# Causal multi-head attention and sign-weight feed-forward layer with layer normalisation

A Trainium2 kernel in raw Bass, and a series of changes to it. Each change is traced through the code, then its result is given.

The kernel walks one list of slotted work items, made by `plan()`, on every engine queue; each queue picks the items it has work for, in the same order. For each of 8 steps (4 head groups by 2 batches) the tensor engine projects queries and keys, the scalar and Pool engines split them into high and low parts in `parts`, and the sync queue copies these into `stack`. The `max` units give row maxima, which enter `stack` as two shift rows; 48 score pieces per step then pass through `Exp` into a 12-slot ring `probs`, and `pv` and `sum` blocks consume them. The `norm` items divide by the sums, and a tail does the output projection, layer normalisation and feed-forward part. Semaphores counted per step and per piece order the engines.

## The inputs

The reference program's inputs, by name, type and shape:

~~~text
L0_attn_x: float32 [2, 1024, 512]
L0_attn_w_qkv: float32 [1536, 512]
L0_attn_b_qkv: float32 [1536]
L0_attn_w_out: float32 [512, 512]
L0_attn_b_out: float32 [512]
L0_ffn_up_weight: float32 [2048, 512]
L0_ffn_down_weight: float32 [512, 2048]
L0_ffn_up_scale: float32 [2048]
L0_ffn_down_scale: float32 [512]
L0_ffn_output_scale: float32 [1]
~~~

## The kernel

This version passes the check below. Parts that the changes do not touch are left out, as marked.

~~~python
import numpy as np
import concourse.bass as bass
from concourse import mybir
from contextlib import ExitStack
FP32 = mybir.dt.float32
FP32R = mybir.dt.float32r
BF16 = mybir.dt.bfloat16
ALU = mybir.AluOpType
ACT = mybir.ActivationFunctionType
AXIS_X = mybir.AxisListType.X
P = 128
BATCH, SEQ, D, HEADS, FF = 2, 1024, 512, 16, 2048
HD = D // HEADS
TOKENS = BATCH * SEQ
DC = D // P
GROUPS = D // P
GH = P // HD
HALF = 512
QT = SEQ // P
STEPS = BATCH * GROUPS
SCALE = float(HD) ** -0.5
NEG = -3.0e38
EPS = 1e-5
PIECES = [(f, j, h) for f in range(2) for j in range(4 * (f + 1)) for h in range(GH)]
NP = len(PIECES)
RING = 12
DIAG = [n for n, (f, j, h) in enumerate(PIECES) if j >= 4 * f]
ND = len(DIAG)
BLOCKS = [11.5, 11.5, 18.5, 18.5, 27.0, 27.0, 34.5, 34.5, 42.5, 42.5, 50.5, 50.5]
UNITS = [(h, i, c) for f in range(2) for h in range(GH) for i in range(4 * f, 4 * f + 4) for c in range(f + 1)]
NU = len(UNITS)
NU0 = 4 * GH
NB = 4
PROJ = [(0, 0), (1, 0), (0, 1), (1, 1)]
PARTS = [(0, 0), (1, 0), (0, 1)]
VT = TOKENS // P
VSTAGE = 3
NJOBS = 18
CH = TOKENS // HALF
TT = HALF // P
HM = FF // P
FIRST_UP = NP * STEPS + 4
def wait(eng, sem, value):
    if value > 0:
        eng.wait_ge(sem, value)
def piece_cols(n):
    f, j, _ = PIECES[n]
    lo = max(HALF * f, P * j)
    return lo, HALF * (f + 1) - lo, lo - HALF * f
def plan():
    todo = []
    def put(slot, what, s=0, n=0):
        todo.append((slot, len(todo), (what, s, n)))
    for n in range(8):
        put(-200, "x", 0, n)
    for c in range(DC):
        put(-200, "w_low", 0, c)
    for c in range(DC):
        put(-195, "wv", 0, c)
    for k in range(NB):
        for m in range(12):
            put(-190 + 10 * k, "proj", 0, 12 * k + m)
        put(-190 + 10 * k, "spill", 0, k)
        put(-190 + 10 * k, "stack", 0, k)
    for n in range(8):
        put(-155, "x", 1, n)
    put(-155, "ones", 0)
    lone = 4
    for j in range(VT):
        for q in range(4):
            put(-150 + 4 * j + q, "v", j, q)
            if j >= lone:
                u = 4 * (j - lone) + q
                put(-150 + 4 * j + q, "max", 0, u)
                if u == NU0 + 1:
                    put(-150 + 4 * j + q, "shift", 0, 0)
        put(-150 + 4 * j + 3, "vout", j)
    put(-85, "ones", 1)
    put(-85, "row_max", 0, 1)
    for k in range(NB):
        for m in range(12):
            put(-84 + 10 * k + 0.5 * m, "proj", 1, 12 * k + m)
        put(-84 + 10 * k + 6, "spill", 1, k)
        put(-84 + 10 * k + 9, "stack", 1, k)
    put(-82, "shift", 0, 1)
    put(-60, "v_rows", 0)
    for s in range(STEPS):
        t = NP * s
        for n in range(NP):
            put(t + n, "score", s, n)
        for g, at in enumerate(BLOCKS):
            put(t + at, "pv", s, g)
            put(t + at, "sum", s, g)
        for q in range(4):
            put(t + 20 + 1.5 * q, "norm", s, q)
            put(t + NP + (3.4 + 0.2 * q if s == STEPS - 1 else 4.2 + 1.5 * q), "norm", s, 4 + q)
        if s + 1 < STEPS:
            slots = [0.7 * u for u in range(5)] + [5 + 1.5 * u for u in range(4)] + [10.5 + 0.7 * u for u in range(7)]
            slots += [17 + 0.7 * u for u in range(4)] + [20.7 + 1.5 * u for u in range(4)]
            slots += [26 + 0.8 * u for u in range(24)]
            for u, at in enumerate(slots):
                put(t + at, "max", s + 1, u)
            put(t + 18.2, "shift", s + 1, 0)
            put(t + 45, "row_max", s + 1, 1)
            put(t + 47.5, "shift", s + 1, 1)
            put(t + 17, "v_rows", s + 1)
        if s + 2 < STEPS:
            for k in range(NB):
                for m in range(12):
                    put(t + 0.5 + 11.5 * k + m * 0.75, "proj", s + 2, 12 * k + m)
                put(t + 0.5 + 11.5 * k + 9, "spill", s + 2, k)
                put(t + (17, 33, 47.9, 47.9)[k], "stack", s + 2, k)
    for g in range(1, GROUPS):
        at = -45 if g == 1 else NP * (2 * g - 3) + 44.5
        put(at, "w_high", g)
        for c in range(DC):
            put(at, "w_low", g, c)
    for k in range(NJOBS):
        at = NP * 6 + 4 + 4 * k
        put(at, "job", 0, k)
        put(at + 7.5, "sign", 0, k)
    last = NP * (STEPS - 1)
    put(last + 1, "fetch", 0)
    for i in range(4):
# ... lines 125 to 127 left out
        put(last + 23 + 5 * i, "y", 0, i)
        put(last + NP + 1, "norm1", 0, i)
        put(last + NP + 1, "turn", 0, i)
    put(last + NP + 0.5, "std1", 0)
# ... lines 132 to 148 left out
def build(nc, x_rows, x_cols, w_qk, w_v, b_qk, b_v, w_out, b_out, up_w, down_w, up_s, down_s, out_s, out):
    top = ExitStack()
    with top:
        def sem(name):
            return top.enter_context(nc.semaphore(name))
        def sb(ctx, name, shape, dt, side=None):
            return ctx.enter_context(nc.sbuf_tensor(name, shape, dt, side=side))
        def pb(name):
            return top.enter_context(nc.psum_tensor(name, [P, HALF], FP32))
        heads_dram = nc.dram_tensor("heads_t", [GROUPS, P, TOKENS], FP32, kind="Internal").ap()
        v_dram = nc.dram_tensor("v_all", [GROUPS, BATCH, P, QT, P], FP32, kind="Internal").ap()
# ... lines 160 to 293 left out
        def proj_bank(s, k):
            return ps_score[0] if s < 2 and k % 2 else ps_proj
        def hidden_used(eng, steps):
            if steps > 0 and steps % HM:
                eng.wait_ge(s_dn, steps - steps // HM)
            elif steps > 0:
                eng.wait_ge(s_dt, TT * (steps // HM))
        def x_piece(b, n):
            f, c = n // DC, n % DC
            p = 8 * b + n
            return c, b * SEQ + f * HALF, p, probs[:, p % RING, :]
        todo = plan()
        block = top.enter_context(nc.Block())
        @block.sync
        def _(sp):
            def load_x(b, n):
                c, t0, p, dst = x_piece(b, n)
                if p >= RING:
                    sp.wait_ge(s_xh, p - RING + 1)
                    sp.wait_ge(s_xl[0], p - RING + 1)
                sp.dma_start(dst, x_cols[c * P:(c + 1) * P, t0:t0 + HALF]).then_inc(s_x[p % RING], 16)
            def load_w(g):
                if g:
                    sp.wait_ge(s_wl, DC * g)
                sp.dma_start(w_raw[:, :, :, :], w_qk[g]).then_inc(s_wd, 16)
            load_w(0)
            sp.wait_ge(s_wd, 16)
            for n in range(4, 8):
                load_x(0, n)
            sp.dma_start(bias_sb[:, :, :], b_qk).then_inc(s_bias, 16)
            for n in range(4):
                sp.wait_ge(s_x[n], 16)
            sp.dma_start(wv_raw[:, :, :], w_v).then_inc(s_wvd, 16)
            for n in range(8):
                load_x(1, n)
            sp.dma_start(v_bias[:, :], b_v.partition_broadcast(P)).then_inc(s_bv, 16)
            load_w(1)
            for what, s, n in todo:
                if what == "v_rows":
                    for i in range(VSTAGE):
                        sp.wait_ge(s_vs[i], 16 * len([j for j in range(QT * (s % 2 + 1)) if j % VSTAGE == i]))
                    wait(sp, s_pv, NP * (s - 1))
                    sp.dma_start(v_rows[:, s % 2, :, :], v_dram[s // 2, s % 2]).then_inc(s_vl[s % 2], 16)
                if what == "w_low" and n == DC - 1 and 0 < s < GROUPS - 1:
                    load_w(s + 1)
                if what == "stack":
                    sp.wait_ge(s_qk, NB * s + n + 1)
                    sp.wait_ge(s_lo, NB * s + n + 1)
                    if s == 1 and n == 0:
                        sp.wait_ge(s_vp, VT)
                        sp.wait_ge(s_ve, VT)
                        for i in range(VSTAGE):
                            sp.wait_ge(s_vs[i], 16 * len(range(i, VT, VSTAGE)))
                    wait(sp, s_score, NP * (s - 2) + (16, 32, NP, NP)[n])
                    t, f = PROJ[n]
                    for h in range(GH):
                        for quad, part in enumerate(((2, 2, 3), (0, 1, 0))[t]):
                            sp.dma_start(stack[s % 2][quad * HD:(quad + 1) * HD, 1 - t, f, h, :].bitcast(FP32),
                                         parts[h * HD:(h + 1) * HD, part, f * HALF:(f + 1) * HALF]
                                         .bitcast(FP32)).then_inc(s_stack[n], 16)
                if what == "shift":
                    sp.wait_ge(s_mh, 2 * s + n + 1)
                    sp.wait_ge(s_ml, 2 * s + n + 1)
                    for r, part in ((96, shift_h), (97, shift_l)):
                        sp.dma_start(stack[s % 2][r:r + 1, 1, n, :, :].rearrange("a h (i q) -> a (h i) q", q=P)
                                     .bitcast(FP32), part[:, n, :].bitcast(FP32)).then_inc(s_md[n], 16)
                if what == "norm" and n % 4 == 3:
                    f = n // 4
                    sp.wait_ge(s_norm, QT * s + n + 1)
                    t0 = (s % 2) * SEQ + f * HALF
                    sp.dma_start(heads_dram[s // 2, :, t0:t0 + HALF], heads_sb[:, f, :]).then_inc(s_st[f], 16)
                if what == "job":
                    if n == 0:
                        sp.wait_ge(s_proj, NB * STEPS)
                        sp.dma_start(b_out_sb[:, :], b_out.partition_broadcast(P)).then_inc(s_c2, 16)
                        sp.dma_start(gain[:, :], down_s.partition_broadcast(P)).then_inc(s_c2, 16)
                        sp.dma_start(gain_one[:, :], out_s.partition_broadcast(P)).then_inc(s_c2, 16)
                        sp.dma_start(up_scale[:, :], up_s).then_inc(s_c2, 16)
                    wait(sp, s_sign, n - 1)
# ... lines 373 to 379 left out
                if what == "fetch":
                    f, b = s % 2, s // 2
                    sp.wait_ge(s_st[f], 16 * (2 * (GROUPS - 1) + b + 1))
                    if s == 0:
                        sp.wait_ge(s_score, NP * (STEPS - 1))
                        sp.wait_ge(s_unit, NU * (STEPS - 1))
                    wait(sp, s_hh, DC * s)
                    wait(sp, s_hlo, DC * s)
# ... lines 388 to 398 left out
        def _(pool):
            nc.gpsimd.memset(causal[:, :], 0.0).then_inc(s_const, 1)
            nc.gpsimd.memset(ident[:, :], 0.0).then_inc(s_const, 1)
            nc.gpsimd.memset(ones[:, :], 1.0).then_inc(s_const, 1)
            nc.gpsimd.memset(maxes[:, :, :], NEG).then_inc(s_const, 1)
            nc.gpsimd.memset(eps[:, :], EPS).then_inc(s_const, 1)
            pool.wait_ge(s_const, 5)
            nc.gpsimd.affine_select(out=causal[:, HALF - P:], in_=causal[:, HALF - P:], compare_op=ALU.is_ge, fill=NEG,
                                    base=0, pattern=[[-1, P]], channel_multiplier=1).then_inc(s_const, 1)
            nc.gpsimd.affine_select(out=ident[:, :], in_=ident[:, :], compare_op=ALU.not_equal, fill=1.0, base=0,
                                    pattern=[[-1, P]], channel_multiplier=1).then_inc(s_const, 1)
            for what, s, n in todo:
                if what == "x" and s == 1:
                    c, t0, p, src = x_piece(1, n)
                    pool.wait_ge(s_xh, p + 1)
                    nc.gpsimd.tensor_tensor(xs[1][:, c, t0:t0 + HALF], src, xs[0][:, c, t0:t0 + HALF].bitcast(FP32),
                                            ALU.subtract).then_inc(s_xl[1], 1)
                if what == "w_low":
                    pool.wait_ge(s_wh, s + 1)
                    nc.gpsimd.tensor_tensor(ws[1][:, n, :, :], w_raw[:, n, :, :], ws[0][:, n, :, :].bitcast(FP32),
                                            ALU.subtract).then_inc(s_wl, 1)
                if what == "wv":
                    pool.wait_ge(s_wvh, n + 1)
                    nc.gpsimd.tensor_tensor(wv[1][:, n, :], wv_raw[:, n, :], wv[0][:, n, :].bitcast(FP32),
                                            ALU.subtract).then_inc(s_wvl, 1)
                if what == "ones":
                    if s == 1:
                        pool.wait_ge(s_vp, VT)
                        pool.wait_ge(s_ve, VT)
                        for i in range(VSTAGE):
                            pool.wait_ge(s_vs[i], 16 * len(range(i, VT, VSTAGE)))
                    pool.wait_ge(s_wl, DC)
                    pool.wait_ge(s_lo, NB)
                    pool.wait_ge(s_xl[1], 8)
                    pool.wait_ge(s_wvl, DC)
                    if s == 1:
                        pool.wait_ge(s_one, 1)
                    nc.gpsimd.memset(stack[s][96:98, 0, :, :].bitcast(FP32), 1.0).then_inc(s_one, 1)
                    pool.wait_ge(s_one, s + 1)
                if what == "spill":
                    t, f = PROJ[n]
                    pool.wait_ge(s_qk, NB * s + n + 1)
                    nc.gpsimd.tensor_tensor(parts[:, 3 - 2 * t, f * HALF:(f + 1) * HALF], qk_full[:, :],
                                            parts[:, 2 - 2 * t, f * HALF:(f + 1) * HALF].bitcast(FP32),
                                            ALU.subtract).then_inc(s_lo, 1)
                if what == "score" and n in DIAG:
                    pool.wait_ge(s_exp, NP * s + n + 1)
                    tile = probs[:, n % RING, 0:P]
                    nc.gpsimd.affine_select(out=tile, in_=tile, compare_op=ALU.is_ge, fill=0.0, base=0,
                                            pattern=[[1, P]], channel_multiplier=-1).then_inc(s_mask, 1)
                if what == "sign" and n < 2:
                    pool.wait_ge(s_sign, n + 1)
                    nc.gpsimd.tensor_tensor(wo[1][:, 2 * n:2 * n + 2, :].rearrange("p c e -> p (c e)"), raw[:, n, :],
                                            wo[0][:, 2 * n:2 * n + 2, :].rearrange("p c e -> p (c e)").bitcast(FP32),
                                            ALU.subtract).then_inc(s_wol, 1)
                if what == "bias":
                    if s == 0 and n == 0:
                        pool.wait_ge(s_c2, 64)
                    pool.wait_ge(s_xt[n], 16 * (s + 1))
                    nc.gpsimd.tensor_tensor(x_tile[:, n, :], x_tile[:, n, :], b_out_sb[:, :],
                                            ALU.add).then_inc(s_xb, 1)
                if what == "up":
                    pool.wait_ge(s_hdh, HM * s + n + 1)
                    hidden_used(pool, HM * s + n - 2)
                    nc.gpsimd.tensor_tensor(hid[1][:, (HM * s + n) % 3, :], hid_raw[:, n % 2, :],
                                            hid[0][:, (HM * s + n) % 3, :].bitcast(FP32), ALU.subtract).then_inc(s_hdl, 1)
        @block.scalar
        def _(act):
            for n in range(4):
                c, t0, p, dst = x_piece(0, n)
                act.dma_start(dst, x_cols[c * P:(c + 1) * P, t0:t0 + HALF]).then_inc(s_x[p], 16)
            for what, s, n in todo:
                if what == "x":
                    c, t0, p, src = x_piece(s, n)
                    act.wait_ge(s_x[p % RING], 16 * (p // RING + 1))
                    nc.scalar.activation(xs[0][:, c, t0:t0 + HALF], src, ACT.Copy).then_inc(s_xh, 1)
                if what == "vout":
                    act.wait_ge(s_ve, s + 1)
                    act.dma_start(v_dram[:, s // QT, :, s % QT, :].rearrange("g p e -> p g e"),
                                 v_stage[:, s % VSTAGE, :].rearrange("p (g e) -> p g e", g=GROUPS)).then_inc(s_vs[s % VSTAGE], 16)
                if what == "wv":
                    if n == 0:
                        act.wait_ge(s_wvd, 16)
                    nc.scalar.activation(wv[0][:, n, :], wv_raw[:, n, :], ACT.Copy).then_inc(s_wvh, 1)
                if what == "spill":
                    t, f = PROJ[n]
                    bank = proj_bank(s, n)
                    bias = bias_sb[:, s // 2, t:t + 1]
                    if s == 0 and n == 0:
                        act.wait_ge(s_bias, 16)
                    act.wait_ge(s_proj, NB * s + n + 1)
                    wait(act, s_lo, NB * s + n)
                    wait(act, s_stack[n], 192 * s)
                    nc.scalar.activation(qk_full[:, :], bank[:, :], ACT.Identity, bias=bias)
                    nc.scalar.activation(parts[:, 2 - 2 * t, f * HALF:(f + 1) * HALF], bank[:, :], ACT.Identity,
                                         bias=bias).then_inc(s_qk, 1)
                if what == "shift":
                    wait(act, s_md[n], 32 * s)
                    act.wait_ge(s_mt, 2 * s + n + 1)
                    nc.scalar.activation(shift_h[:, n, :], ps_turn[0:NU0, 0:P], ACT.Copy,
                                         scale=-1.0).then_inc(s_mh, 1)
                if what == "score":
                    _, width, _ = piece_cols(n)
                    off = P if width == P else 0
                    if s == 0 and n == 0:
                        act.wait_ge(s_xl[0], 8)
                        act.wait_ge(s_xl[1], 8)
                    act.wait_ge(s_score, NP * s + n + 1)
                    wait(act, s_pv, NP * s + n - RING + 1)
                    nc.scalar.activation(probs[:, n % RING, 0:width], ps_score[n % 2][:, off:off + width],
                                         ACT.Exp, scale=SCALE).then_inc(s_exp, 1)
                if what == "sign":
                    act.wait_ge(s_raw[n % 2], 16 * (n // 2 + 1))
                    src = raw[:, n % 2, :]
                    if n < 2:
                        nc.scalar.activation(wo[0][:, 2 * n:2 * n + 2, :].rearrange("p c e -> p (c e)"), src,
                                             ACT.Copy).then_inc(s_sign, 1)
                    elif n < 10:
                        nc.scalar.activation(up_sb[:, 2 * (n - 2):2 * (n - 1), :, :].rearrange("p m c e -> p (m c e)"),
                                             src, ACT.Sign).then_inc(s_sign, 1)
                    else:
                        if n == 10:
                            for k in range(NB):
                                act.wait_ge(s_stack[k], 192 * STEPS)
                            act.wait_ge(s_lo, NB * STEPS)
                        nc.scalar.activation(down_sb[:, 2 * (n - 10):2 * (n - 9), :].rearrange("p m e -> p (m e)"),
                                             src, ACT.Sign).then_inc(s_sign, 1)
                if what == "split":
                    if n == 0:
                        act.wait_ge(s_hl, 16 * (s + 1))
                        wait(act, s_up, HM * (s - 1))
                        if s == 1:
                            act.wait_ge(s_score, NP * STEPS)
                    nc.scalar.activation(turned[s % 2][0][:, n, :], heads_raw[:, n, :], ACT.Copy).then_inc(s_hh, 1)
                if what == "std1":
                    act.wait_ge(s_mom, TT)
                    nc.scalar.activation(std1[:, :], mom1[:, :, 1], ACT.Sqrt, bias=eps[:, :]).then_inc(s_sq1, TT)
                if what == "ln1":
                    act.wait_ge(s_mom, TT * s + n + 1)
                    nc.scalar.activation(std1[:, n:n + 1], mom1[:, n, 1:2], ACT.Sqrt, bias=eps[:, :]).then_inc(s_sq1, 1)
                if what == "turn":
                    act.wait_ge(s_tt, TT * s + n + 1)
                    nc.scalar.activation(turned[s % 2][0][:, :, n * P:(n + 1) * P],
                                         ps_turn2[:, :].rearrange("p (c q) -> p c q", c=DC),
                                         ACT.Copy).then_inc(s_th, 1)
                if what == "up":
                    if s == 0 and n == 0:
                        act.wait_ge(s_c2, 64)
                        act.wait_ge(s_score, NP * STEPS)
                    act.wait_ge(s_up, HM * s + n + 1)
                    wait(act, s_hdl, HM * s + n - 1)
                    nc.scalar.activation(hid_raw[:, n % 2, :], ps_up[n % 2][:, :], ACT.Relu,
                                         scale=up_scale[:, n:n + 1]).then_inc(s_hr, 1)
                if what == "ln2":
                    act.wait_ge(s_mom2, TT * s + n + 1)
                    nc.scalar.activation(std2[:, :], mom2[:, 1:2], ACT.Sqrt, bias=eps[:, :]).then_inc(s_sq2, 1)
        @block.vector
        def _(dve):
            dve.wait_ge(s_wd, 16)
            nc.vector.tensor_copy(ws[0][:, :, :, :], w_raw[:, :, :, :]).then_inc(s_wh, 1)
            bn = 0
            rs = 0
            for what, s, n in todo:
                if what == "x" and s == 0:
                    c, t0, p, src = x_piece(0, n)
                    dve.wait_ge(s_xh, p + 1)
                    nc.vector.tensor_tensor(xs[1][:, c, t0:t0 + HALF], src, xs[0][:, c, t0:t0 + HALF].bitcast(FP32),
                                            ALU.subtract).then_inc(s_xl[0], 1)
                if what == "vout":
                    if s == 0:
                        dve.wait_ge(s_bv, 16)
                    dve.wait_ge(s_vp, s + 1)
                    wait(dve, s_vs[s % VSTAGE], 16 * (s // VSTAGE))
                    nc.vector.tensor_tensor(v_stage[:, s % VSTAGE, :], v_bank[s % 3][:, :], v_bias[:, :],
                                            ALU.add).then_inc(s_ve, 1)
                if what == "w_high":
                    dve.wait_ge(s_wd, 16 * (s + 1))
                    dve.wait_ge(s_proj, 2 * NB * s)
                    nc.vector.tensor_copy(ws[0][:, :, :, :], w_raw[:, :, :, :]).then_inc(s_wh, 1)
                if what == "max":
# ... lines 579 to 582 left out
                    if n == 0 or n == NU0:
                        wait(dve, s_mt, 2 * s + n // NU0 - 1)
                    dve.wait_ge(s_unit, NU * s + n + 1)
                    if c == i // 4:
# ... lines 587 to 593 left out
                if what == "row_max":
                    dve.wait_ge(s_max, NU * (s + 1))
                    wait(dve, s_mt, 2 * s)
                    nc.vector.tensor_tensor(row_max[:, :], maxes[:, 0, NU0:], maxes[:, 1, NU0:], ALU.max).then_inc(s_mc, 1)
                if what == "shift":
                    wait(dve, s_md[n], 32 * s)
# ... lines 600 to 603 left out
                if what == "norm":
                    f, q = n // 4, n % 4
                    cols = slice(q * P, (q + 1) * P)
                    dve.wait_ge(s_pv, NP * s + (NP if f else 4 * GH))
                    if q == 0:
                        wait(dve, s_norm, QT * s + n)
                        wait(dve, s_st[f], 16 * s)
                    nc.vector.reciprocal(heads_sb[:, f, cols], ps_sum[:, cols]).then_inc(s_rc, 1)
                    dve.wait_ge(s_rc, QT * s + n + 1)
                    nc.vector.tensor_tensor(heads_sb[:, f, cols], ps_heads[:, cols], heads_sb[:, f, cols],
                                            ALU.mult).then_inc(s_norm, 1)
# ... lines 615 to 633 left out
                if what == "ln1":
                    if n == 0 and s == 1:
                        dve.wait_ge(s_pv, NP * STEPS)
                    dve.wait_ge(s_sq1, TT * s + n + 1)
                    nc.vector.reciprocal(rstd1[:, n:n + 1], std1[:, n:n + 1]).then_inc(s_rs, 1)
# ... lines 639 to 680 left out
        def _(pe):
            for what, s, n in todo:
                if what == "proj":
# ... lines 684 to 694 left out
                    if s < 2 and t == 0 and xp == 1:
                        pe.wait_ge(s_xl[b], DC * f + c + 1)
                    if m == 0:
                        wait(pe, s_qk, NB * s + k - (s < 2))
                    mm = nc.tensor.matmul(proj_bank(s, k)[:, :], ws[wp][:, c, t, :], xs[xp][:, c, t0:t0 + HALF],
                                          start=(m == 0), stop=(m == 11))
                    if m == 11:
                        mm.then_inc(s_proj, 1)
                if what == "v":
                    j = s
                    b, f = j // QT, j % QT // 4
                    for m in range(3 * n, 3 * n + 3):
                        (wp, xp), c = ((0, 0), (0, 1), (1, 0))[m // DC], m % DC
                        if m == 0:
                            wait(pe, s_ve, j - 2)
                        if j % 4 == 0 and m < DC:
                            pe.wait_ge(s_xh, 8 * b + DC * f + c + 1)
                        if j % 4 == 0 and xp == 1:
                            pe.wait_ge(s_xl[b], DC * f + c + 1)
                        if j == 0 and m < DC:
                            pe.wait_ge(s_wvh, c + 1)
                        if j == 0 and wp == 1:
                            pe.wait_ge(s_wvl, c + 1)
                        mm = nc.tensor.matmul(v_bank[j % 3][:, :], xs[xp][:, c, j * P:(j + 1) * P], wv[wp][:, c, :],
                                              start=(m == 0), stop=(m == 11))
                    if n == 3:
                        mm.then_inc(s_vp, 1)
                if what == "max":
                    h, i, c = UNITS[n]
                    width = P * (i % 4 + 1) if c == i // 4 else HALF
                    f = i // 4
                    if n == 0 or n == NU0:
                        pe.wait_ge(s_stack[2 * f], 192 * (s + 1))
                        pe.wait_ge(s_stack[2 * f + 1], 192 * (s + 1))
                    if n % 3 == 0:
                        wait(pe, s_ml, 2 * s + (n > NU0))
                    wait(pe, s_max, NU * s + n - 2)
                    nc.tensor.matmul(ps_unit[n % 3][:, 0:width], stack[s % 2][0:96, 1, f, h, i % 4 * P:(i % 4 + 1) * P],
                                     stack[s % 2][0:96, 0, c, h, 0:width], start=True, stop=True).then_inc(s_unit, 1)
                if what == "shift":
                    if s == 0 and n == 0:
                        pe.wait_ge(s_const, 7)
                    if n == 0:
                        pe.wait_ge(s_max, NU * s + NU0)
                    else:
                        pe.wait_ge(s_mc, s + 1)
                    nc.tensor.transpose(ps_turn[0:NU0, 0:P], row_max[:, :] if n else maxes[:, 0, 0:NU0],
                                        ident[:, :]).then_inc(s_mt, 1)
                if what == "score":
                    f, j, h = PIECES[n]
                    lo, width, _ = piece_cols(n)
                    off = P if width == P else 0
                    if n == 0:
                        pe.wait_ge(s_md[0], 32 * (s + 1))
                        if s < 2:
                            pe.wait_ge(s_one, s + 1)
                        if s == 0:
                            pe.wait_ge(s_qk, 2 * NB)
                            pe.wait_ge(s_ve, VT)
                    if n == 4 * GH:
                        pe.wait_ge(s_md[1], 32 * (s + 1))
                    wait(pe, s_exp, NP * s + n - 1)
                    nc.tensor.matmul(ps_score[n % 2][:, 0:width + off],
                                     stack[s % 2][0:98, 0, j // 4, h, j % 4 * P:(j % 4 + 1) * P],
                                     stack[s % 2][0:98, 1, f, h, lo - off - HALF * f:lo + width - HALF * f],
                                     start=True, stop=True).then_inc(s_score, 1)
                if what in ("pv", "sum"):
                    f, j, _ = PIECES[GH * n]
                    _, width, at = piece_cols(GH * n)
                    if what == "pv" and j == 0:
                        wait(pe, s_norm, QT * s + 4 * f)
                        if f == 0:
                            pe.wait_ge(s_vl[s % 2], 16 * (s // 2 + 1))
                    for h in range(GH):
# ... lines 769 to 777 left out
                        else:
                            pe.wait_ge(s_exp, NP * s + k + 1)
                        nc.tensor.matmul(ps_heads[rows, at:at + width], v_rows[:, s % 2, j, rows],
                                         probs[:, k % RING, 0:width], **args)
                if what == "attn":
                    if n == 0:
                        pe.wait_ge(s_hlo, DC * (s + 1))
                        if s == 0:
                            pe.wait_ge(s_ml, 2 * STEPS)
                            pe.wait_ge(s_sign, 2)
                            pe.wait_ge(s_wol, 2)
# ... lines 789 to 794 left out
                if what == "turn":
                    pe.wait_ge(s_h1, TT * s + n + 1)
                    wait(pe, s_tl, TT * s + n)
                    if s == 0 and n == 0:
                        pe.wait_ge(s_max, NU * STEPS)
                    for c in range(DC):
                        mm = nc.tensor.transpose(ps_turn2[:, c * P:(c + 1) * P], h1[s % 2][:, n, c * P:(c + 1) * P],
                                                 ident[:, :])
                    mm.then_inc(s_tt, 1)
                if what == "up":
                    if n == 0:
                        pe.wait_ge(s_tl, TT * (s + 1))
                        if s == 0:
                            pe.wait_ge(s_sign, NJOBS)
                            pe.wait_ge(s_max, NU * STEPS)
                    wait(pe, s_hr, HM * s + n - 1)
                    for m in range(2 * DC):
# ... lines 812 to 815 left out
                if what == "down":
                    pe.wait_ge(s_hdl, HM * s + n + 1)
                    if s == 0 and n == 0:
                        pe.wait_ge(s_exp, NP * STEPS)
                        pe.wait_ge(s_norm, QT * STEPS)
                    for i in range(TT):
                        if n == 0:
# ... lines 823 to 833 left out
def kernel(L0_attn_x, L0_attn_w_qkv, L0_attn_b_qkv, L0_attn_w_out, L0_attn_b_out, L0_ffn_up_weight,
# ... lines 835 to 857 left out
    args = [nc.dram_tensor(name, a.shape, FP32, kind="ExternalInput").ap() for name, a in arrays.items()]
    out = nc.dram_tensor("out", (TOKENS, D), FP32, kind="ExternalOutput").ap()
# ... lines 860 to 863 left out
~~~

## The check

Each version is built for the chip and then run in the instruction-level simulator with its race detector on. The run must end, and the outputs must be finite and agree with the reference within bounds. A version can fail by a data race (a PSUM bank conflict among them), a semaphore race, a deadlock, NaN or inf, wrong values, a read of memory that it has not written, or a refusal by the build. The simulator fills memory that was never written with NaN and refuses most reads of bytes that still belong to an earlier tile.

## Change 1, to the kernel above

This one passes the check and is taken as given; some later changes start from it.

~~~diff
--- before.py
+++ after.py
@@ -26,7 +26,7 @@
 RING = 12
 DIAG = [n for n, (f, j, h) in enumerate(PIECES) if j >= 4 * f]
 ND = len(DIAG)
-BLOCKS = [11.5, 11.5, 18.5, 18.5, 27.0, 27.0, 34.5, 34.5, 42.5, 42.5, 50.5, 50.5]
+BLOCKS = [10.5, 12.5, 15.5, 18.5, 26.5, 28.5, 31.5, 35.5, 39.5, 43.5, 47.5, 50.5]
 UNITS = [(h, i, c) for f in range(2) for h in range(GH) for i in range(4 * f, 4 * f + 4) for c in range(f + 1)]
 NU = len(UNITS)
 NU0 = 4 * GH
@@ -55,16 +55,16 @@
         put(-200, "x", 0, n)
     for c in range(DC):
         put(-200, "w_low", 0, c)
-    for c in range(DC):
-        put(-195, "wv", 0, c)
+    put(-200, "ones", 0)
     for k in range(NB):
         for m in range(12):
             put(-190 + 10 * k, "proj", 0, 12 * k + m)
         put(-190 + 10 * k, "spill", 0, k)
-        put(-190 + 10 * k, "stack", 0, k)
+        put(-155, "stack", 0, k)
+    for c in range(DC):
+        put(-170 + 1, "wv", 0, c)
     for n in range(8):
         put(-155, "x", 1, n)
-    put(-155, "ones", 0)
     lone = 4
     for j in range(VT):
         for q in range(4):
@@ -317,18 +317,19 @@
                     sp.wait_ge(s_wl, DC * g)
                 sp.dma_start(w_raw[:, :, :, :], w_qk[g]).then_inc(s_wd, 16)
             load_w(0)
-            sp.wait_ge(s_wd, 16)
             for n in range(4, 8):
                 load_x(0, n)
             sp.dma_start(bias_sb[:, :, :], b_qk).then_inc(s_bias, 16)
-            for n in range(4):
-                sp.wait_ge(s_x[n], 16)
             sp.dma_start(wv_raw[:, :, :], w_v).then_inc(s_wvd, 16)
+            sp.dma_start(v_bias[:, :], b_v.partition_broadcast(P)).then_inc(s_bv, 16)
             for n in range(8):
                 load_x(1, n)
-            sp.dma_start(v_bias[:, :], b_v.partition_broadcast(P)).then_inc(s_bv, 16)
             load_w(1)
             for what, s, n in todo:
+                if what == "vout":
+                    sp.wait_ge(s_ve, s + 1)
+                    sp.dma_start(v_dram[:, s // QT, :, s % QT, :].rearrange("g p e -> p g e"),
+                                 v_stage[:, s % VSTAGE, :].rearrange("p (g e) -> p g e", g=GROUPS)).then_inc(s_vs[s % VSTAGE], 16)
                 if what == "v_rows":
                     for i in range(VSTAGE):
                         sp.wait_ge(s_vs[i], 16 * len([j for j in range(QT * (s % 2 + 1)) if j % VSTAGE == i]))
@@ -428,11 +429,10 @@
                         for i in range(VSTAGE):
                             pool.wait_ge(s_vs[i], 16 * len(range(i, VT, VSTAGE)))
                     pool.wait_ge(s_wl, DC)
-                    pool.wait_ge(s_lo, NB)
-                    pool.wait_ge(s_xl[1], 8)
-                    pool.wait_ge(s_wvl, DC)
                     if s == 1:
-                        pool.wait_ge(s_one, 1)
+                        pool.wait_ge(s_lo, NB)
+                        pool.wait_ge(s_xl[1], 8)
+                        pool.wait_ge(s_wvl, DC)
                     nc.gpsimd.memset(stack[s][96:98, 0, :, :].bitcast(FP32), 1.0).then_inc(s_one, 1)
                     pool.wait_ge(s_one, s + 1)
                 if what == "spill":
@@ -472,10 +472,6 @@
                     c, t0, p, src = x_piece(s, n)
                     act.wait_ge(s_x[p % RING], 16 * (p // RING + 1))
                     nc.scalar.activation(xs[0][:, c, t0:t0 + HALF], src, ACT.Copy).then_inc(s_xh, 1)
-                if what == "vout":
-                    act.wait_ge(s_ve, s + 1)
-                    act.dma_start(v_dram[:, s // QT, :, s % QT, :].rearrange("g p e -> p g e"),
-                                 v_stage[:, s % VSTAGE, :].rearrange("p (g e) -> p g e", g=GROUPS)).then_inc(s_vs[s % VSTAGE], 16)
                 if what == "wv":
                     if n == 0:
                         act.wait_ge(s_wvd, 16)
@@ -488,7 +484,7 @@
                         act.wait_ge(s_bias, 16)
                     act.wait_ge(s_proj, NB * s + n + 1)
                     wait(act, s_lo, NB * s + n)
-                    wait(act, s_stack[n], 192 * s)
+                    wait(act, s_stack[n], 48 * s)
                     nc.scalar.activation(qk_full[:, :], bank[:, :], ACT.Identity, bias=bias)
                     nc.scalar.activation(parts[:, 2 - 2 * t, f * HALF:(f + 1) * HALF], bank[:, :], ACT.Identity,
                                          bias=bias).then_inc(s_qk, 1)
~~~

## Change 2, on top of change 1

~~~diff
--- before.py
+++ after.py
@@ -484,7 +484,7 @@
                         act.wait_ge(s_bias, 16)
                     act.wait_ge(s_proj, NB * s + n + 1)
                     wait(act, s_lo, NB * s + n)
-                    wait(act, s_stack[n], 48 * s)
+                    wait(act, s_stack[n], 192 * s)
                     nc.scalar.activation(qk_full[:, :], bank[:, :], ACT.Identity, bias=bias)
                     nc.scalar.activation(parts[:, 2 - 2 * t, f * HALF:(f + 1) * HALF], bank[:, :], ACT.Identity,
                                          bias=bias).then_inc(s_qk, 1)
~~~

The change raises the count that the scalar engine's `spill` waits for on `s_stack[n]` from `48 * s` to `192 * s`. Two things are to be checked: whether `192 * s` equals what the stack copies of all earlier steps add to `s_stack[n]`, and whether the sync queue can issue those copies without needing anything the scalar engine does after this wait.

A `stack` item loops over `GH` = 4 heads and three `quad` values: 12 transfers, each with `.then_inc(s_stack[n], 16)`, so 192 per item. Each step has one item per `n`, so steps 0 to s-1 add exactly `192 * s`. The copies of step s need `s_qk` at `NB * s + n + 1`, which this same `spill` raises after the wait. The count can thus be met only when every earlier copy out of that piece of `parts` has landed.

Ahead of this wait the scalar queue passes `act.wait_ge(s_proj, NB * s + n + 1)`. On the tensor queue, `max` units 0 and 16 of step s-1 wait for `192 * s` on `s_stack[0]`, `s_stack[1]` and on `s_stack[2]`, `s_stack[3]`. For s = 1 these units stand at slots -134 and -118 and `proj` starts at -84. For s >= 2 they stand at 0 and 17 of step s-2, while `proj` 0 starts at 0.5 and `proj` 2 at 23.5.

So once `s_proj` has arrived, all 12 copies per step are in, and the new wait never blocks the queue that issues them.

Verdict: it passes the check.

Result: the version passed the check.

## Change 3, to the kernel above

~~~diff
--- before.py
+++ after.py
@@ -26,7 +26,7 @@
 RING = 12
 DIAG = [n for n, (f, j, h) in enumerate(PIECES) if j >= 4 * f]
 ND = len(DIAG)
-BLOCKS = [11.5, 11.5, 18.5, 18.5, 27.0, 27.0, 34.5, 34.5, 42.5, 42.5, 50.5, 50.5]
+BLOCKS = [10.5, 12.5, 15.5, 18.5, 26.5, 28.5, 31.5, 35.5, 39.5, 43.5, 47.5, 50.5]
 UNITS = [(h, i, c) for f in range(2) for h in range(GH) for i in range(4 * f, 4 * f + 4) for c in range(f + 1)]
 NU = len(UNITS)
 NU0 = 4 * GH
~~~

The change gives the twelve `pv` and `sum` blocks of each step new, separate slots in `BLOCKS`. Two things are to be checked: whether each block falls after the scores it consumes and before any score whose progress needs its slots of `probs` freed, and whether the waits on `s_norm` at each half's first block are met by `norm` work that can run by then.

Block g consumes pieces 4g to 4g+3, whose scores stand at slots 4g to 4g+3 of the step. The new slots 10.5, 12.5, 15.5, 18.5, 26.5, 28.5, 31.5, 35.5, 39.5, 43.5, 47.5, 50.5 lie at least 3.5 behind score 4g+3. `Exp` of piece n waits for `s_pv` at `NP * s + n - RING + 1`, and score n waits for `s_exp` at `NP * s + n - 1`. Score n therefore needs piece n-14 consumed, and the first score that needs block g is 4g+14: 14, 18, 22 up to 58. Every block stands at least 3.5 ahead of that one, so the ring of 12 always drains.

Block 0 waits for `s_norm` at `QT * s`. The previous step's last four `norm` items stand at 4.2, 5.7, 7.2 and 8.7 of this step, behind that step's block 11 at 2.5 and ahead of 10.5.

Block 4 waits for `QT * s + 4`. The first-half `norm` items at 20 to 24.5 need 16 pieces, finished by block 3 at 18.5, and precede 26.5. In the last step, `norm` starts at 51.4, behind block 11 at 50.5.

Verdict: it passes the check.

Result: the version passed the check.

## Change 4, on top of change 2

~~~diff
--- before.py
+++ after.py
@@ -72,7 +72,7 @@
             if j >= lone:
                 u = 4 * (j - lone) + q
                 put(-150 + 4 * j + q, "max", 0, u)
-                if u == NU0 + 1:
+                if u == NU0 + 3:
                     put(-150 + 4 * j + q, "shift", 0, 0)
         put(-150 + 4 * j + 3, "vout", j)
     put(-85, "ones", 1)
~~~

The change places the first `shift` of step 0 after `max` unit `NU0 + 3` instead of after unit `NU0 + 1`. Two things are to be checked: whether the shift rows reach `stack[0]` before the first score reads them under `s_md[0]`, and whether every `max` unit that waits on `s_ml` comes after the transpose that leads to that count.

Unit 19 is placed with j = 8 and q = 3, slot -115, so the first `shift` moves there from -117. The sync queue sends two rows of 16 each on `s_md[0]`, and score 0 of step 0, at slot 0, waits for 32. The rows are still planned well ahead of that score.

The tensor queue now holds units 16, 17, 18, 19 and only then the transpose. Unit 18 meets `if n % 3 == 0`, and `wait(pe, s_ml, 2 * s + (n > NU0))` asks for 1, while `s_ml` is 0. That count stands for `shift_l`, made by the vector queue's `shift` item, which now follows its `max` items 16 to 19. At item 18 the vector queue waits for `s_unit` at `NU * s + n + 1` = 19, but only units 0 to 17 have run, which gives 18.

So unit 18 needs `s_ml`, the vector `shift` stands behind item 18, and item 18 needs unit 18. The scalar `shift` waits as well, for `s_mt` at 1, from the transpose queued behind unit 18. No queue can move again.

Verdict: it deadlocks.

Result: the version deadlocked.

~~~text
DeadlockException: Deadlock detected!
simulate(): machine quiescent with 11 timeline(s) still parked — deadlock:
  Core 0: PE waits for DVE, DVE waits for PE.
  Core 0: PE is stuck at I-5622 (EventSemaphore, just before kernel.py:728): shift_low_ready (Sem144) is 0 and must be >= 1. DVE I-3547 (TensorScalarPtr, kernel.py:597) would add 1, but comes 3 instructions after I-3543, where DVE is stuck; 15 more instructions would add to it.
  Core 0: DVE is stuck at I-3543 (TensorReduce, kernel.py:588): unit_scores_ready (Sem139) is 18 and must be >= 19. PE I-5623 (Matmult, kernel.py:728) would add 1, but comes 1 instruction after I-5622, where PE is stuck; 365 more instructions would add to it.
[cut]
~~~

## Change 5, on top of change 1

~~~diff
--- before.py
+++ after.py
@@ -93,7 +93,7 @@
             put(t + at, "sum", s, g)
         for q in range(4):
             put(t + 20 + 1.5 * q, "norm", s, q)
-            put(t + NP + (3.4 + 0.2 * q if s == STEPS - 1 else 4.2 + 1.5 * q), "norm", s, 4 + q)
+            put(t + NP + 4.2 + 1.5 * q, "norm", s, 4 + q)
         if s + 1 < STEPS:
             slots = [0.7 * u for u in range(5)] + [5 + 1.5 * u for u in range(4)] + [10.5 + 0.7 * u for u in range(7)]
             slots += [17 + 0.7 * u for u in range(4)] + [20.7 + 1.5 * u for u in range(4)]
@@ -515,7 +515,7 @@
                     else:
                         if n == 10:
                             for k in range(NB):
-                                act.wait_ge(s_stack[k], 192 * STEPS)
+                                act.wait_ge(s_stack[k], 48 * STEPS)
                             act.wait_ge(s_lo, NB * STEPS)
                         nc.scalar.activation(down_sb[:, 2 * (n - 10):2 * (n - 9), :].rearrange("p m e -> p (m e)"),
                                              src, ACT.Sign).then_inc(s_sign, 1)
@@ -720,8 +720,8 @@
                     width = P * (i % 4 + 1) if c == i // 4 else HALF
                     f = i // 4
                     if n == 0 or n == NU0:
-                        pe.wait_ge(s_stack[2 * f], 192 * (s + 1))
-                        pe.wait_ge(s_stack[2 * f + 1], 192 * (s + 1))
+                        pe.wait_ge(s_stack[2 * f], 48 * (s + 1))
+                        pe.wait_ge(s_stack[2 * f + 1], 48 * (s + 1))
                     if n % 3 == 0:
                         wait(pe, s_ml, 2 * s + (n > NU0))
                     wait(pe, s_max, NU * s + n - 2)
~~~

The change gives the last step's second-half `norm` items the common slots and lowers the `s_stack` counts awaited by `max` and `sign` job 10 to multiples of 48. Two things are to be checked: whether no engine needs these `norm` results before the vector queue can reach them, and whether the awaited counts mean that every copy into `stack` has landed before `max` reads it.

The last step's four items move from slots 387.4 to 388.0 to slots 388.2, 389.7, 391.2 and 392.7, past `FIRST_UP = NP * STEPS + 4`, slot 388. The first `down` on the tensor queue waits for all 64 counts of `s_norm`, so the order that put these results no later than slot 388 is lost. The slots of the `up` and `down` items are left out, so the printed lines do not show whether this alone breaks the tail; unit 0 of `max` comes first, at slot -134.

The `stack` item of step 0 for `n` = 0 issues 12 copies, each adding 16 to `s_stack[0]`: 192 in all. Unit 0 now waits for 48, the worth of any three. Issue order does not help: the Trainium skill's page "DMA: Bandwidth & Descriptors" says a count shared by transfers in flight can be filled by a later one. Head 0's three copies can reach 48, and so can head 3's. The matmul may then read rows of `stack[0]` not yet landed, on a chip too.

The `spill` wait `48 * s` loses the cover that the `max` waits gave it, and `sign` job 10 accepts 384 of 1536, both at later slots.

Verdict: it fails with a semaphore race.

Result: the version failed with a semaphore race.

~~~text
SemaphoreRace: PE (I-5514) waits for semaphore $135 stack_filled_q0 >= 48, which can be met by SP (I-80) (incremented it to 16), SP (I-81) (incremented it to 32), SP (I-82) (incremented it to 48) and also by SP (I-89) (incremented it to 160), SP (I-90) (incremented it to 176), SP (I-91) (incremented it to 192): on hardware the wait may pass after either.
~~~
